# A change to a kernel

A Trainium2 kernel in Tile for eight cores. Each change is traced through the code before it is run; then its result is given, and at the end why.

## The inputs

From the reference program:

~~~python
kernel_name = 'mk_audio_tower_d1_tok_audfeat256_r4_027551'
~~~

The reference program's inputs, by name, type and shape, before any split over the cores:

~~~text
x: bfloat16 [128, 375, 64]
L0_tok_A_log: bfloat16 [3, 64, 64]
L0_tok_D: bfloat16 [3, 64]
L0_tok_W_dbc: bfloat16 [3, 129, 64]
L0_tok_W_dt: bfloat16 [3, 64, 1]
L0_tok_b_dt: bfloat16 [3, 64]
L0_attn_Lambda_re: bfloat16 [64]
L0_attn_Lambda_im: bfloat16 [64]
L0_attn_B: bfloat16 [64, 64, 2]
L0_attn_C: bfloat16 [64, 64, 2]
L0_attn_D: bfloat16 [64]
L0_attn_log_step: bfloat16 [64, 1]
L0_ffn_router_w: bfloat16 [32, 64]
L0_ffn_router_b: bfloat16 [32]
L0_ffn_W1: bfloat16 [32, 64, 16]
L0_ffn_b1: bfloat16 [32, 16]
L0_ffn_W2: bfloat16 [32, 16, 64]
L0_ffn_b2: bfloat16 [32, 64]
~~~

## The kernel

This version passes the check below. Parts that the changes do not touch are left out, as marked.

~~~python
import random
import ml_dtypes
import numpy as np
from concourse import mybir
BF = mybir.dt.bfloat16
F32 = mybir.dt.float32
F16 = mybir.dt.float16
I32 = mybir.dt.int32
ALU = mybir.AluOpType
ACT = mybir.ActivationFunctionType
AX = mybir.AxisListType
STEPS = (372, 186, 93)
UB = (16, 8, 8)
NU = (3, 2, 2)
NS = (4, 2, 2)
GATE = 60
MB = (7, 5, 5)
PRE = (1, 1, 1)
PLAN = dict(bonus=(50.0, 0.0, 0.0), jitter=0.0, seed=0, caps={"misc": 2, "u": 2, "y": 1, "H": 5, "h": 1})
PRE = (1, 1, 1)
CAPS = {"misc": 2, "u": 2, "y": 1, "H": 5, "h": 1}
PIECES = ((0, 8), (8, 11), (11, 12))
TWO_PI = 6.2831850
def input_shard_spec():
    return {"x": (("core_a", "core_b", "hbm"), None, None)}
def _consts():
    p = np.arange(128)
    t8, bp = (p // 8) % 8, p % 8
    cols = {}
    cols["ident"] = np.eye(128)
    cols["i2"] = (p[:, None] % 64 == np.arange(64)[None]).astype(float)
    cols["m8t"] = (t8[:, None] == np.arange(8)[None]).astype(float)
    cols["m8"] = (bp[:, None] == np.arange(8)[None]).astype(float)
    h = p // 64
    c = np.arange(64)
    ct, cb, ch = c // 16, (c // 2) % 8, c % 2
    cols["spair"] = 0.5 * ((t8[:, None] // 2 == ct) & (bp[:, None] == cb) & (h[:, None] == ch))
    c = np.arange(128)
    ct, cb, ch = c // 16, (c // 2) % 8, c % 2
    cols["sfull"] = 1.0 * ((t8[:, None] == ct) & (bp[:, None] == cb) & (h[:, None] == ch))
    cols["ones"] = np.ones((128, 128))
    c = np.arange(512)
    cols["ec"] = np.where(p[:, None] == c[None] // 16, -1e30, 0.0)
    cols["nio"] = np.broadcast_to(32.0 - np.arange(32)[None], (128, 32))
    cols["tt"] = np.broadcast_to(np.arange(96.0)[None], (128, 96))
    off, arrs, o = {}, [], 0
    for k, v in cols.items():
        off[k] = (o, v.shape[1])
        o += v.shape[1]
        arrs.append(v.astype(np.float32))
    return off, np.ascontiguousarray(np.concatenate(arrs, 1)).astype(ml_dtypes.bfloat16)
def kernel(tc, ins, outs):
    nc = tc.nc
    with tc.sbuf_pool(name="cst", bufs=1) as cst, tc.psum_pool(
        name="ps", bufs=1
    ) as ps:
        _body(tc, nc, ins, outs, cst, ps)
def _body(tc, nc, ins, outs, cst, ps):
    V, S, G, T = nc.vector, nc.scalar, nc.gpsimd, nc.tensor
    off, carr = _consts()
    x = ins["x"]
    ct = cst.tile([128, carr.shape[1]], BF, name="ct")
    cd = nc.inline_tensor(carr)
    def K(name, rows=128):
        o, n = off[name]
        return ct[0:rows, o : o + n]
    NXT = 47
    xr = cst.tile([128, NXT, 64], BF, name="xr")
    V.memset(xr[:, NXT - 1, :], 0.0)
    def load_x(eng, k):
        for h in range(2):
            eng.dma_start(
                out=xr[64 * h : 64 * h + 64, k, :],
                in_=x[8 * h : 8 * h + 8, 8 * k : 8 * k + 8, :].rearrange("b t e -> t b e"),
            )
    def load_x_rest(k0):
        xv = x[:, 0:368, :].rearrange("b (k t) e -> b t k e", t=8)
        for i in range(8):
            for h in range(2):
                nc.sync.dma_start(
                    out=xr[64 * h + 8 * i : 64 * h + 8 * i + 8, k0:46, :],
                    in_=xv[8 * h : 8 * h + 8, i, k0:46, :],
                )
        for h in range(2):
# ... lines 85 to 89 left out
    al = cst.tile([128, 3, 64], BF, name="al")
    wr = cst.tile([128, 3, 64], BF, name="wr")
    wd = cst.tile([1, 3, 64], BF, name="wd")
    wt = cst.tile([1, 3, 64], BF, name="wt")
    bd = cst.tile([128, 3], BF, name="bd")
    brow = cst.tile([128, 3, 64], BF, name="brow")
    V.memset(brow[:], 0.0)
    for h in range(2):
        nc.sync.dma_start(out=al[64 * h : 64 * h + 64, :, :], in_=ins["L0_tok_A_log"][:, :, :].rearrange("l e n -> e l n"))
    G.dma_start(out=ct[:], in_=cd[:, :])
    load_x(nc.sync, 0)
    load_x(nc.sync, 1)
    nc.sync.dma_start(out=wr[:], in_=ins["L0_tok_W_dbc"][:, 1:129, :].rearrange("l c e -> c l e"))
    G.dma_start(out=wd[:], in_=ins["L0_tok_W_dbc"][:, 0:1, :].rearrange("l c e -> c l e"))
    G.dma_start(out=wt[:], in_=ins["L0_tok_W_dt"][:, :, :].rearrange("l e c -> c l e"))
    for h in range(2):
        G.dma_start(out=brow[64 * h : 64 * h + 1, :, :], in_=ins["L0_tok_b_dt"][:, :].unsqueeze(0))
# ... lines 107 to 110 left out
    prm = cst.tile([128, 3], BF, name="prm")
    for h in range(2):
        for i, nm in enumerate(("L0_attn_Lambda_re", "L0_attn_Lambda_im")):
            nc.sync.dma_start(out=prm[64 * h : 64 * h + 64, i : i + 1], in_=ins[nm][:].unsqueeze(1))
        nc.sync.dma_start(out=prm[64 * h : 64 * h + 64, 2:3], in_=ins["L0_attn_log_step"][:, :])
    bt = cst.tile([64, 64, 2], BF, name="bt")
    cc = cst.tile([64, 64, 2], BF, name="cc")
    dd = cst.tile([64, 1], BF, name="dd")
    rw = cst.tile([32, 64], BF, name="rw")
    w1 = cst.tile([65, 512], BF, name="w1")
    w2 = cst.tile([128, 4, 64], BF, name="w2")
    b2w = cst.tile([32, 64], BF, name="b2w")
    rwt = cst.tile([65, 32], BF, name="rwt")
# ... lines 124 to 132 left out
    ident = K("ident")
    i2 = K("i2")
    def bank(i):
        return ps.tile([128, 512], F32, name=f"bank{i}")
    sc = cst.tile([128, 16], F32, name="sc")
    ang = cst.tile([128, 2, 96], F32, name="ang")
    angi = cst.tile([128, 2, 96], I32, name="angi")
    trig = cst.tile([128, 2, 96], F32, name="trig")
    cosT, sinT = trig[:, 0, :], trig[:, 1, :]
    ob = cst.tile([128, 12, 64], BF, name="ob")
    gat = [nc.dram_tensor(f"gat{i}", [128, 512 * (k1 - k0)], BF) for i, (k0, k1) in enumerate(PIECES[:-1])]
    gat.append(cst.tile([128, 64 * (STEPS[2] - 8 * PIECES[-1][0])], BF, name="gat"))
    with tc.issue_after(pre0.ins):
        with tc.sbuf_pool(name="wk", bufs=2) as wk, tc.sbuf_pool(name="mp", bufs=1) as mp:
            _main(**{k: v for k, v in locals().items()})
def _main(tc, nc, ins, outs, mp, wk, ps, V, S, G, T, K, xr, al, wr, wd, wt, bd, brow, prm, ang, angi, bt, cc, dd, rw, w1, w2, b2w, rwt,
          ident, i2, bank, sc, trig, NXT, ob, gat, **_):
    lre, lim, dl, r_, thn = (sc[:, i : i + 1] for i in range(5))
    cosT, sinT = trig[:, 0, :], trig[:, 1, :]
    bdf = mp.tile([128, 3], F32, name="bdf")
    G.tensor_copy(out=bdf[:], in_=bd[:])
    abf = mp.tile([128, 3, 64], BF, name="abf")
    HS = (slice(0, 64), slice(64, 128))
    S.activation(out=abf[:].rearrange("p l n -> p (l n)"), in_=al[:].rearrange("p l n -> p (l n)"), func=ACT.Exp)
    W = []
    def wu_piece(eng, wu, l, e0, e1):
        eng.tensor_tensor(
            out=wu[:, e0:e1, :],
            in0=abf[:, l, :].unsqueeze(1).to_broadcast([128, e1 - e0, 64]),
            in1=i2[:, e0:e1].unsqueeze(2).to_broadcast([128, e1 - e0, 64]),
            op=ALU.mult,
        )
    for l in range(3):
        wu = mp.tile([128, 64, 64], BF, name=f"wu{l}")
        wall = mp.tile([128, 192], BF, name=f"wall{l}")
        dup = mp.tile([128, 128], BF, name=f"dup{l}")
        p = bank(l)
        for hs in HS:
            T.matmul(p[hs, 0:64], lhsT=wd[:, l, :], rhs=wt[:, l, :], start=True, stop=True)
        for hs in HS:
            T.matmul(p[hs, 64:192], lhsT=wr[:, l, :], rhs=ident, start=True, stop=True)
        V.tensor_copy(out=wall[:], in_=p[:, 0:192])
        V.tensor_scalar(
            out=dup[:].rearrange("p (b e) -> p b e", b=2), in0=i2.unsqueeze(1).to_broadcast([128, 2, 64]),
            scalar1=bdf[:, l : l + 1], scalar2=0.5 if l < 2 else 1.0, op0=ALU.mult, op1=ALU.mult,
        )
        if l == 0:
            wu_piece(V, wu, 0, 0, 40)
            wu_piece(G, wu, 0, 40, 64)
        W.append((wu, wall[:, 0:64], wall[:, 64:192], dup))
    xT = [None] + [mp.tile([128, n * 64], BF, name=f"xT{l}") for l, n in ((1, 24), (2, 12))]
    x0t = {}
    for l, n in ((1, 186), (2, 93)):
        V.memset(xT[l][:, 8 * n :], 0.0)
    ct2 = [[mp.tile([128, 8, 8, 2], BF, name=f"ct2{l}_{i}") for i in range(NS[l])] for l in range(3)]
    xd = [[mp.tile([128, 8, 8, 2], BF, name=f"xd{l}_{i}") for i in range(NS[l])] for l in range(3)]
    for l in range(3):
        for tl in ct2[l] + xd[l]:
            V.memset(tl[:], 0.0)
    nblk = [(s + 7) // 8 for s in STEPS]
    sch = Sched()
    add = sch.add
    E = mybir.EngineType
    groups = [((0, 256), (256, 512)), ((0, 512),), ((0, 512),)]
    blk = [[dict() for _ in range(n)] for n in nblk]
    mt = [dict(), dict(), dict()]
    xav = [dict(), dict(), dict()]
    stepop = [dict(), dict(), dict()]
    brel = [dict(), dict(), dict()]
    aops = [dict(), dict(), dict()]
    ublk = [[dict() for _ in range((s + UB[l] - 1) // UB[l])] for l, s in enumerate(STEPS)]
    def xload(k0):
        ks = range(k0, min(k0 + 2, NXT))
        n = 64 * len(ks)
        st = {}
        def pe():
            st["p"] = bank(sch.bank)
            for i, k in enumerate(ks):
                for hs in HS:
                    T.matmul(st["p"][hs, 64 * i : 64 * i + 64], lhsT=xr[hs, k, :], rhs=i2[hs, :], start=True, stop=True)
        def ev():
            x0t[k0 // 2] = xt = wk.tile([128, 128], BF, name="xT0", bufs=4)
            if n < 128:
                V.memset(xt[:, n:], 0.0)
            S.activation(out=xt[:, 0:n], in_=st["p"][:, 0:n], func=ACT.Copy)
        vt = 8 * k0 - 40
        war = [brel[0][k0 - 7]] if k0 >= 8 else []
        o = add("PM", 66, war, pe, vt, acquire="misc", ni=8)
        o = add("A", 158, [o], ev, vt, release="misc")
        for k in ks:
            xav[0][k] = [o]
    def ufront(l, kb):
        wu, w2b, wbc, dup = W[l]
        ub = UB[l]
        N = 8 * ub
        sc_ = 2**l
        vt = sc_ * ub * kb - 14
        xv = lambda: x0t[kb][:] if l == 0 else xT[l][:, N * kb : N * kb + N]
        B = ublk[l][kb]
        subs = [k for k in range(kb * ub // 8, (kb + 1) * ub // 8) if k < nblk[l]]
        war = []
        if kb >= NU[l]:
            war = [stepop[l][ub * (kb - NU[l] + 1) - 2]]
        if kb >= 2:
            war.append(aops[l][kb - 2])
        xdep = [o for k in subs for o in xav[l][k]]
        def pe1():
            p = B["p"] = bank(sch.bank)
            for i, hs in enumerate(HS):
                T.matmul(p[hs, 0:N], lhsT=w2b[hs], rhs=xv()[hs], start=True, stop=False, skip_group_check=True)
            for hs in HS:
                T.matmul(p[hs, 0:N], lhsT=brow[hs, l, :], rhs=K("ones")[hs, 0:N], start=False, stop=True, skip_group_check=True)
        def abs_():
            B["sp"] = wk.tile([128, 128], F32, name="sp", bufs=3)
            S.activation(out=B["sp"][:, 0:N], in_=B["p"][:, 0:N], func=ACT.Abs)
        def exp_():
            S.activation(out=B["sp"][:, 0:N], in_=B["sp"][:, 0:N], func=ACT.Exp, scale=-1.0)
        def ln_():
            S.activation(out=B["sp"][:, 0:N], in_=B["sp"][:, 0:N], func=ACT.Ln, bias=1.0)
        def dT_():
            B["dT"] = wk.tile([128, N], BF, name=f"dT{l}")
            V.scalar_tensor_tensor(out=B["dT"][:], in0=B["p"][:, 0:N], scalar=0.0, in1=B["sp"][:, 0:N], op0=ALU.max, op1=ALU.add)
        def dxT_():
            B["dxT"] = wk.tile([128, N], BF, name=f"dxT{l}")
            G.tensor_mul(out=B["dxT"][:], in0=B["dT"][:], in1=xv())
        def swap_():
            B["pu"] = bank(sch.bank)
            for i, hs in enumerate(HS):
                T.matmul(B["pu"][HS[1 - i], 0:N], lhsT=i2[hs, :], rhs=B["dT"][hs], start=True, stop=True)
        def dTs_():
            B["dTs"] = wk.tile([128, N], BF, name=f"dTs{l}")
            S.activation(out=B["dTs"][:], in_=B["pu"][:, 0:N], func=ACT.Copy)
        o1 = add("PM", N * 1.03, xdep + war, pe1, vt, acquire="misc", ni=8)
        oa = add("A", 51 + N * 0.834, [o1], abs_, vt)
        oe = add("A", 94 + N * 0.834, [oa], exp_, vt)
        ol = add("A", 94 + N * 0.834, [oe], ln_, vt)
        od = add("V", 68 + N * 1.04, [ol], dT_, vt - 20, release="misc")
        B["dxT_op"] = add("G", 135 + N * 2, [od], dxT_, vt - 20)
        os_ = add("PS", N * 0.52, [od], swap_, vt, acquire="u", ni=4)
        ots = add("A", 51 + N * 0.834, [os_], dTs_, vt, release="u")
        for k in subs:
            sfront(l, k)
        ne = 512 // N
        ng = 64 // ne
        last = None
        for g in range(ng):
            def u1(lo, g=g):
                if lo == 0:
                    B[f"u{g}"] = bank(sch.bank)
                    if g == 0:
                        B["a"] = wk.tile([128, N, 64], F16, name=f"a{l}", bufs=NU[l])
                for i in range(lo, lo + ne // 2):
                    for j, hs in enumerate(HS):
                        T.matmul(B[f"u{g}"][HS[1 - j], N * i : N * i + N], lhsT=wu[hs, ne * g + i, :], rhs=B["dTs"][hs], start=True, stop=True)
            def ex(g=g):
                S.activation(
                    out=B["a"][:, :, ne * g : ne * g + ne].rearrange("p c e -> p e c"),
                    in_=B[f"u{g}"][:].rearrange("p (e c) -> p e c", e=ne),
                    func=ACT.Exp,
                    scale=-1.0,
                )
            v = vt + sc_ * g / 2
            o = add("PS", 133, [ots] + wuop[l] + ([last] if last else []), lambda f=u1: f(0), v, acquire="u", ni=2 * ne)
            o = add("PS", 133, [o], lambda f=u1: f(ne // 2), v, ni=2 * ne)
            last = o
            ox_ = add("A", 478, [o], ex, v, release="u")
        aops[l][kb] = ox_
    def sfront(l, k):
        wu, w2b, wbc, dup = W[l]
        sc_ = 2**l
        vt = sc_ * 8 * k - 12
        xv = lambda: x0t[k // 2][:, 64 * (k % 2) : 64 * (k % 2) + 64] if l == 0 else xT[l][:, 64 * k : 64 * k + 64]
        B = blk[l][k]
        kb, r = divmod(k, UB[l] // 8)
        U = ublk[l][kb]
        ns = NS[l]
        war = [stepop[l][8 * (k - ns + 1) - 1], brel[l][k - ns]] if k >= ns else []
        c2 = B["c2"] = ct2[l][k % ns]
        def pe2():
            p = B["p"] = bank(sch.bank)
            for hs in HS:
                T.matmul(p[hs, 64:192], lhsT=xv()[hs], rhs=wbc[hs, :], start=True, stop=True)
            for hs in HS:
                T.matmul(p[hs, 192:256], lhsT=U["dxT"][hs, 64 * r : 64 * r + 64], rhs=i2[hs, :], start=True, stop=True)
            for hs in HS:
                T.matmul(p[hs, 0:64], lhsT=wbc[hs, 64:128], rhs=xv()[hs], start=True, stop=True)
        def rw_():
            B["rw"] = wk.tile([128, 3, 64], BF, name=f"rw{l}", bufs=ns)
            S.activation(out=B["rw"][:].rearrange("p a e -> p (a e)"), in_=B["p"][:, 64:256], func=ACT.Copy)
        def c2_():
            for h, hs in enumerate(HS):
                S.activation(
                    out=c2[hs, :, :, h],
                    in_=B["p"][hs, 0:64].rearrange("p (t b) -> p t b", b=8),
                    func=ACT.Copy,
                    scale=0.5 if l < 2 else 1.0,
                )
        def cb_():
            junk = wk.tile([128, 64], BF, name="junk")
            B["cb"] = wk.tile([128, 1], F32, name=f"cb{l}")
            V.scalar_tensor_tensor(
                out=junk[:], in0=B["rw"][:, 0, :], scalar=1.0, in1=B["rw"][:, 1, :], op0=ALU.mult, op1=ALU.mult, accum_out=B["cb"][:]
            )
        def Bd_():
            B["Bd"] = wk.tile([128, 8, 64], BF, name=f"Bd{l}", bufs=ns)
            G.tensor_mul(
                out=B["Bd"][:],
                in0=B["rw"][:, 0:1, :].to_broadcast([128, 8, 64]),
                in1=K("m8t").unsqueeze(2).to_broadcast([128, 8, 64]),
            )
        def dxd_():
            B["dxd"] = wk.tile([128, 8, 64], BF, name=f"dxd{l}", bufs=ns)
            G.tensor_mul(
                out=B["dxd"][:],
                in0=B["rw"][:, 2:3, :].to_broadcast([128, 8, 64]),
                in1=K("m8").unsqueeze(2).to_broadcast([128, 8, 64]),
            )
        def w_():
            B["w"] = wk.tile([128, 2, 64], BF, name=f"w{l}", bufs=ns)
            G.tensor_scalar(
                out=B["w"][:], in0=B["rw"][:, 2:3, :].to_broadcast([128, 2, 64]), scalar1=B["cb"][:], scalar2=None, op0=ALU.mult
            )
        def xd_():
            for h, hs in enumerate(HS):
                G.tensor_copy(out=xd[l][k % ns][hs, :, :, h], in_=xv()[hs].rearrange("p (t b) -> p t b", b=8))
        o1 = add("PM", 137, xav[l][k] + war + [U["dxT_op"]], pe2, vt, acquire="misc", ni=12)
        orw = add("A", 211, [o1], rw_, vt)
        oc = add("A", 160, [o1, orw], c2_, vt, release="misc")
        oB = add("G", 995, [orw], Bd_, vt)
        oD = add("G", 995, [orw], dxd_, vt)
        ocb = add("V", 135, [orw], cb_, vt + 10)
        ow = add("G", 500, [ocb], w_, vt + 10)
        ox = add("G", 352, xav[l][k] + war, xd_, vt + 10)
        B["ops"] = dict(Bd=oB, dxd=oD, w=ow, c2=oc, xd=ox)
    def steps(l, t):
        k, i = divmod(t, 8)
        sc_ = 2**l
        vt = sc_ * t + 60 * l
        B = blk[l][k]
        t1 = t + 1
        k1 = t1 // UB[l]
        if t1 >= STEPS[l]:
            return
        mb = MB[l]
        r1 = t1 % UB[l]
        ng = len(groups[l])
        outs_ = []
        for gi, (lo, hi) in enumerate(groups[l]):
            key = (t, gi)
            n = hi - lo
            st = {}
            def outer(lo=lo, hi=hi, st=st):
                st["H"] = H = bank(sch.bank)
                for hs in HS:
                    T.matmul(
                        H[hs, 0 : hi - lo],
                        lhsT=B["Bd"][hs, i, :],
                        rhs=B["dxd"][hs].rearrange("p b e -> p (b e)")[:, lo:hi],
                        start=True,
                        stop=t == 0,
                        skip_group_check=True,
                    )
            def idm(lo=lo, hi=hi, st=st):
                for hs in HS:
                    T.matmul(st["H"][hs, 0 : hi - lo], lhsT=i2[hs, :], rhs=mt[l][t // 2][hs, t % 2, lo:hi], start=False, stop=True, skip_group_check=True)
            def mul(lo=lo, hi=hi, st=st, gi=gi):
                if (t1 % 2 == 0 or t1 == 1) and gi == 0:
                    mt[l][t1 // 2] = wk.tile([128, 2, 512], BF, name=f"m{l}", bufs=mb)
                a1 = ublk[l][k1]["a"]
                V.tensor_tensor(
                    out=mt[l][t1 // 2][:, t1 % 2, lo:hi],
                    in0=st["H"][:, 0 : hi - lo],
                    in1=a1[:, 8 * r1 : 8 * r1 + 8, :].rearrange("p b e -> p (b e)")[:, lo:hi],
                    op=ALU.mult,
                )
            prev = [stepop[l][(t - 1, gi)]] if t > 0 else []
            before = [stepop[l][(t - PRE[l], gi)]] if t >= PRE[l] else []
            o = add("PM", n * 0.513, before + [B["ops"]["Bd"], B["ops"]["dxd"]], outer, vt + sc_ * (PRE[l] - 1), acquire="H", ni=4, crit=l)
            if t > 0:
                o = add("PM", n * 0.513, prev + [o], idm, vt, ni=4, crit=l)
            deps = [o, aops[l][k1]]
            if gi == 0 and (t1 % 2 == 0 or t1 == 1):
                j = t1 // 2 - mb
                if j >= 0:
                    deps.append(brel[l][(2 * j + 1) // 8])
            elif gi > 0:
                deps.append(outs_[0])
            o = add("V", 602 if n == 512 else 335, deps, mul, vt, release="H", crit=l)
            stepop[l][(t, gi)] = o
            outs_.append(o)
        stepop[l][t] = outs_[-1]
    def burst(l, k):
        lo8, hi = 8 * k, min(8 * k + 8, STEPS[l])
        sc_ = 2**l
        vt = sc_ * (hi + 2)
        B = blk[l][k]
        n = 64 if l < 2 else 128
        ops = B["ops"]
        def c():
            y = B["y"] = bank(sch.bank)
            T.matmul(
                y[:, 0:n], lhsT=B["w"][:].rearrange("p a e -> p (a e)"), rhs=K("spair" if l < 2 else "sfull"),
                start=True, stop=False, skip_group_check=True,
            )
            xz, dup = xd[l][k % NS[l]], W[l][3]
            for s in range(2 if l < 2 else 1):
                rhs = xz[:, s::2, :, :] if l < 2 else xz[:]
                T.matmul(y[:, 0:n].rearrange("p (t b h) -> p t b h", b=8, h=2), lhsT=dup[:], rhs=rhs, start=False, stop=False, skip_group_check=True)
            for t in range(max(lo8, 1), hi):
                i = t % 8
                co = 16 * (i // 2 if l < 2 else i)
                for q in range(4):
                    T.matmul(
                        y[:, co + 4 * q : co + 4 * q + 4],
                        lhsT=mt[l][t // 2][:, t % 2, 128 * q : 128 * q + 128],
                        rhs=B["c2"][:, i, 2 * q : 2 * q + 2, :].rearrange("p a b -> p (a b)"),
                        start=False,
                        stop=t == hi - 1 and q == 3,
                        skip_group_check=True,
                    )
        ts = [t for t in range(max(lo8, 1), hi)]
        o = add("PC", 110 + 108 * len(ts), [ops["w"], ops["c2"], ops["xd"]] + [stepop[l][t - 1] for t in ts[-1:]], c, vt, acquire="y", ni=6 + 8 * len(ts))
        nt = hi - lo8
        if l < 2:
            nt //= 2
            def ev():
                for h, hs in enumerate(HS):
                    src = B["y"][hs, 0:64].rearrange("p (t q a b) -> p t q a b", q=4, a=2, b=2)[:, 0:nt, :, h, :]
                    dst = xT[l + 1][hs, 32 * k : 32 * k + 8 * nt].rearrange("p (t q b) -> p t q b", q=4, b=2)
                    S.activation(out=dst, in_=src, func=ACT.Copy)
            o = add("A", 156, [o], ev, vt, release="y")
            xav[l + 1].setdefault(k // 2, []).append(o)
        else:
            def ev():
                for h in range(2):
                    src = B["y"][HS[h], 0:128].rearrange("p (t q a b) -> p t q a b", q=4, a=2, b=2)[:, 0:nt, :, h, :]
                    dst = x3[HS[h], k % 4, 0:nt, :].rearrange("p t (b q a) -> p t q a b", b=2, q=4)[:, :, :, h, :]
                    S.activation(out=dst, in_=src, func=ACT.Copy)
            o = add("A", 210, [o] + ([rop[k - 4]] if k >= 4 else []), ev, vt, release="y")
            chunk(k, o)
        brel[l][k] = o
    lre, lim, dl, r_, thn = (sc[:, i : i + 1] for i in range(5))
    def trig_dl():
        S.activation(out=dl, in_=prm[:, 2:3], func=ACT.Exp)
    def trig_r():
        V.tensor_copy(out=sc[:, 0:2], in_=prm[:, 0:2])
        V.tensor_mul(out=thn, in0=lim, in1=dl)
        V.tensor_scalar(out=ang[:, 1, :], in0=K("tt"), scalar1=thn, scalar2=1.0 / (2.0 * np.pi), op0=ALU.mult, op1=ALU.mult)
        V.tensor_scalar(out=ang[:, 0, :], in0=ang[:, 1, :], scalar1=0.25, scalar2=None, op0=ALU.add)
        V.tensor_copy(out=angi[:], in_=ang[:])
        V.tensor_tensor(out=ang[:], in0=ang[:], in1=angi[:], op=ALU.subtract)
    def trig_sin():
        S.activation(out=r_, in_=lre, func=ACT.Exp, scale=dl)
        S.activation(out=trig[:], in_=ang[:], func=ACT.Sin, scale=TWO_PI)
        S.preload_act_table_set("natural_log_exp_and_others")
    wuop = [[], [], []]
    F = {}
    rop = {}
    scans, fins = {}, {}
    carry = {}
    def ft(name, shape, dt=F32, bufs=1):
        return wk.tile(shape, dt, name=name, bufs=bufs)
    x3 = mp.tile([128, 4, 8, 16], F32, name="x3")
    xnT2 = [mp.tile([65, 128], BF, name=f"xnT{i}") for i in range(2)]
    rm = mp.tile([128, 16, 8], F32, name="rm")
    i2f = mp.tile([128, 64], F32, name="i2f")
    bw = mp.tile([64, 2, 128], BF, name="bw")
    cw = mp.tile([128, 2, 64], BF, name="cw")
    dg = mp.tile([64, 64], BF, name="dg")
    df = mp.tile([64, 1], F32, name="df")
    bb = mp.tile([64, 4, 64], BF, name="bb")
    ccat = mp.tile([64, 2, 2, 64], BF, name="ccat")
# ... lines 505 to 508 left out
    G.memset(x3[:], 0.0)
    V.tensor_copy(out=i2f[:], in_=i2)
    def s5_weights(dep):
        lre, lim, dl, r_, thn = (sc[:, i : i + 1] for i in range(5))
# ... lines 513 to 516 left out
        st = {}
        def g1():
            G.tensor_mul(out=nre, in0=rr, in1=c1)
            G.tensor_scalar(out=nre, in0=nre, scalar1=-1.0, scalar2=None, op0=ALU.add)
            G.tensor_mul(out=nim, in0=rr, in1=s1)
            G.tensor_mul(out=t0, in0=lr, in1=lr)
            G.tensor_mul(out=t1, in0=li, in1=li)
            G.tensor_add(out=t0, in0=t0, in1=t1)
        def v1():
            V.reciprocal(out=inv, in_=t0)
        def g2():
            G.tensor_mul(out=fre, in0=nre, in1=lr)
            G.tensor_mul(out=t0, in0=nim, in1=li)
            G.tensor_add(out=fre, in0=fre, in1=t0)
            G.tensor_mul(out=fre, in0=fre, in1=inv)
            G.tensor_mul(out=fim, in0=nim, in1=lr)
            G.tensor_mul(out=t0, in0=nre, in1=li)
            G.tensor_sub(out=fim, in0=fim, in1=t0)
            G.tensor_mul(out=fim, in0=fim, in1=inv)
        def g3():
            b0 = ft("ta", [128, 128], bufs=2)
            b1 = ft("tb", [128, 128], bufs=2)
            bf = [b0[0:64, 0:64], b0[0:64, 64:128], b1[0:64, 0:64], b1[0:64, 64:128]]
            G.tensor_scalar(out=bf[0], in0=br, scalar1=fre, scalar2=None, op0=ALU.mult)
            G.tensor_scalar(out=bf[1], in0=bi, scalar1=fim, scalar2=None, op0=ALU.mult)
            G.tensor_scalar(out=bf[2], in0=bi, scalar1=fre, scalar2=None, op0=ALU.mult)
            G.tensor_scalar(out=bf[3], in0=br, scalar1=fim, scalar2=None, op0=ALU.mult)
            G.tensor_sub(out=bb[:, 0, :], in0=bf[0], in1=bf[1])
            G.tensor_add(out=bb[:, 1, :], in0=bf[2], in1=bf[3])
            G.tensor_copy(out=bb[:, 2, :], in_=bb[:, 1, :])
            G.tensor_sub(out=bb[:, 3, :], in0=bf[1], in1=bf[0])
        def g4():
            for i, (j, f) in enumerate(((0, 2.0), (1, -2.0), (1, -2.0), (0, -2.0))):
                G.tensor_scalar(out=ccat[:, i // 2, i % 2, :], in0=cc[:, :, j], scalar1=f, scalar2=None, op0=ALU.mult)
            G.tensor_copy(out=df[:], in_=dd[:])
            G.tensor_scalar(out=dg[:], in0=ident[0:64, 0:64], scalar1=df[:], scalar2=None, op0=ALU.mult)
        def g5():
            G.tensor_scalar(out=rm[:].rearrange("p b t -> p (b t)"), in0=ident[:, 0:1].to_broadcast([128, 128]), scalar1=0.0, scalar2=r_, op0=ALU.mult, op1=ALU.add)
            G.memset(rm[:, :, 0:1], 0.0)
        def pe():
            p = st["p"] = bank(sch.bank)
            for i in range(4):
                T.matmul(p[0:64, 64 * i : 64 * i + 64], lhsT=bb[:, i, :], rhs=ident[0:64, 0:64], start=True, stop=True)
        def pe2():
            p = st["p"]
            for i in range(2):
                T.matmul(p[:, 256 + 64 * i : 320 + 64 * i], lhsT=ccat[:, i, :, :].rearrange("p a b -> p (a b)"), rhs=ident[0:64, 0:64], start=True, stop=True)
            T.matmul(p[0:64, 384:416], lhsT=rw[:], rhs=ident[0:32, 0:32], start=True, stop=True)
        def cp():
            p = st["p"]
            S.activation(out=bw[:].rearrange("p a b -> p (a b)"), in_=p[0:64, 0:256], func=ACT.Copy)
            S.activation(out=cw[:].rearrange("p a b -> p (a b)"), in_=p[:, 256:384], func=ACT.Copy)
            S.activation(out=rwt[0:64, :], in_=p[0:64, 384:416], func=ACT.Copy)
        o = add("G", 900, [dep], g1, 50)
        o = add("V", 90, [o], v1, 50)
# ... lines 572 to 574 left out
        o5 = add("G", 500, [o], g5, 52)
        o = add("PC", 250, [o], pe, 52, acquire="y", ni=8)
        o = add("PC", 250, [o], pe2, 52, ni=6)
        o = add("A", 600, [o], cp, 52, release="y")
        return [o, o5]
    def chunk(k, evop):
        chunk_(k, evop)
        for i, (k0, k1) in enumerate(PIECES):
            if k == k1 - 1:
                gather(i)
    def chunk_(k, evop):
        C = {}
        vt = 2000 + k
        c2b = 2
        LK = "misc"
        def ln(src, dst_name):
            def bn():
                C["st"] = ft("lnst", [128, 6], bufs=2)
                C["mv"] = ft("lnmv", [128, 2], bufs=2)
                V.bn_stats(out=C["st"][:], in_=C[src][:])
                V.bn_aggr(out=C["mv"][:], in_=C["st"][:])
            def lnl():
                C["rs"] = ft("lnrs", [128, 1], bufs=2)
                S.activation(out=C["rs"][:], in_=C["mv"][:, 1:2], func=ACT.Ln, bias=eps)
            def lne():
                S.activation(out=C["rs"][:], in_=C["rs"][:], func=ACT.Exp, scale=-0.5)
            def ap():
                C[dst_name] = ft(dst_name, [128, 64], BF, c2b)
                V.tensor_scalar(out=C[dst_name][:], in0=C[src][:], scalar1=C["mv"][:, 0:1], scalar2=C["rs"][:], op0=ALU.subtract, op1=ALU.mult)
            return bn, lnl, lne, ap
        def seq(o, ops):
            for eng, dur, fn, kw in ops:
                o = add(eng, dur, o if isinstance(o, list) else [o], fn, vt, **kw)
            return o
        def R():
            C["p"] = bank(sch.bank)
            T.matmul(C["p"][:, 0:64], lhsT=x3[:, k % 4, :, :].rearrange("p t b -> p (t b)"), rhs=i2f[:], start=True, stop=True)
        def Rc():
            C["R"] = ft("Rk", [128, 64], bufs=c2b)
            S.activation(out=C["R"][:], in_=C["p"][:, 0:64], func=ACT.Copy)
        o = rop[k] = add("PC", 400, [evop, stepop[0][GATE]] + ([fins[k - 2]] if k >= 2 else []), R, vt, acquire=LK, ni=2)
        o = add("A", 104, [o], Rc, vt, release=LK)
        l1, l2, l3, l4 = ln("R", "un")
        def tr():
            C["p"] = bank(sch.bank)
            T.matmul(C["p"][0:64, 0:128], lhsT=C["un"][:], rhs=ident, start=True, stop=True)
        def trc():
            C["uT"] = ft("uT", [64, 128], BF, c2b)
            S.activation(out=C["uT"][:], in_=C["p"][0:64, 0:128], func=ACT.Copy)
        def Bu():
            C["p"] = bank(sch.bank)
            for i in range(2):
                T.matmul(C["p"][:, 128 * i : 128 * i + 128], lhsT=bw[:, i, :], rhs=C["uT"][:], start=True, stop=True)
        def tab(tb_):
            return tb_[:, 8 * k : 8 * k + 8]
        def rot():
            C["ta"] = ft("ta", [128, 128], bufs=2)
            C["tb"] = ft("tb", [128, 128], bufs=2)
            for i, (nm, tb_) in enumerate((("ta", cosT), ("tb", sinT))):
                V.tensor_tensor(
                    out=C[nm][:].rearrange("p (b t) -> p t b", t=8),
                    in0=C["p"][:, 128 * i : 128 * i + 128].rearrange("p (t b) -> p t b", b=16),
                    in1=tab(tb_).unsqueeze(2).to_broadcast([128, 8, 16]),
                    op=ALU.mult,
                )
        def zadd():
            C["zin"] = ft("zin", [128, 16, 8])
            V.tensor_tensor(out=C["zin"][:].rearrange("p b t -> p (b t)"), in0=C["ta"][:], in1=C["tb"][:], op=ALU.add)
            if k:
                V.scalar_tensor_tensor(
                    out=C["zin"][:, :, 0], in0=carry["z"][:, :, 7], scalar=sc[:, 3:4], in1=C["zin"][:, :, 0], op0=ALU.mult, op1=ALU.add
                )
        def scan():
            C["z"] = carry["z"] = ft("z", [128, 16, 8], bufs=2)
            fl = lambda t_: t_[:].rearrange("p b t -> p (b t)")
            V.tensor_tensor_scan(out=fl(C["z"]), data0=fl(rm), data1=fl(C["zin"]), initial=0.0, op0=ALU.mult, op1=ALU.add)
        def wab(nm, tb_, eng):
            def f():
                C[nm] = ft(nm, [128, 128], BF, c2b)
                eng.tensor_tensor(
                    out=C[nm][:].rearrange("p (t b) -> p b t", b=16),
                    in0=C["z"][:],
                    in1=tab(tb_).unsqueeze(1).to_broadcast([128, 16, 8]),
                    op=ALU.mult,
                )
            return f
        def X4p():
            C["p"] = bank(sch.bank)
            o_ = C["p"][:, 0:64]
            T.matmul(o_, lhsT=C["uT"][:], rhs=dg[:], start=True, stop=False)
            T.matmul(o_, lhsT=C["wa"][:], rhs=cw[:, 0, :], start=False, stop=False)
            T.matmul(o_, lhsT=C["wb"][:], rhs=cw[:, 1, :], start=False, stop=True)
        def X4():
            C["X4"] = ft("X4", [128, 64], bufs=c2b)
            V.tensor_tensor(out=C["X4"][:], in0=C["p"][:, 0:64], in1=C["R"][:], op=ALU.add)
        o = seq(
            o,
            [
# ... lines 673 to 675 left out
                ("V", 160, l4, {}),
                ("PC", 66, tr, dict(acquire=LK, ni=2)),
                ("A", 158, trc, dict(release=LK)),
            ],
        )
        o = seq(
            [o] + F["w"],
            [
                ("PC", 132, Bu, dict(acquire=LK, ni=4)),
                ("V", 400, rot, dict(release=LK)),
            ],
        )
        o = seq([o] + ([scans[k - 1]] if k else []), [("V", 280, zadd, {}), ("V", 330, scan, {})])
        scans[k] = o
        oa = add("V", 200, [o], wab("wa", cosT, V), vt)
        ob_ = add("G", 400, [o], wab("wb", sinT, G), vt)
        o = add("PC", 100, [oa, ob_], X4p, vt, acquire=LK, ni=6)
        o = add("V", 133, [o], X4, vt, release=LK)
        m1, m2, m3, m4 = ln("X4", "xn")
        def tr2():
            C["p"] = bank(sch.bank)
            T.matmul(C["p"][0:64, 0:128], lhsT=C["xn"][:], rhs=ident, start=True, stop=True)
        def tr2c():
            S.activation(out=xnT2[k % 2][0:64, :], in_=C["p"][0:64, 0:128], func=ACT.Copy)
        def lgp():
            C["p"] = bank(sch.bank)
            T.matmul(C["p"][:, 0:32], lhsT=xnT2[k % 2][:], rhs=rwt[:], start=True, stop=True)
        def route():
            lg = C["p"][:, 0:32]
            C["mx"] = ft("mx", [128, 2], bufs=2)
            eq = ft("eq", [128, 32], BF, 2)
            V.tensor_reduce(out=C["mx"][:, 0:1], in_=lg, axis=AX.X, op=ALU.max)
            V.scalar_tensor_tensor(out=eq[:], in0=lg, scalar=C["mx"][:, 0:1], in1=K("nio"), op0=ALU.is_equal, op1=ALU.mult)
            C["eq"] = eq
        def route2():
            V.tensor_reduce(out=C["mx"][:, 1:2], in_=C["eq"][:], axis=AX.X, op=ALU.max)
            C["noh"] = ft("noh", [128, 32], BF, c2b)
            V.tensor_scalar(out=C["noh"][:], in0=K("nio"), scalar1=C["mx"][:, 1:2], scalar2=None, op0=ALU.not_equal)
        def tr3():
            C["p"] = bank(sch.bank)
            T.matmul(C["p"][0:32, 0:128], lhsT=C["noh"][:], rhs=ident, start=True, stop=True)
        def tr3c():
            C["nohT"] = ft("nohT", [32, 128], BF, c2b)
            S.activation(out=C["nohT"][:], in_=C["p"][0:32, 0:128], func=ACT.Copy)
        def tr3d():
            C["ohT"] = ft("ohT", [32, 128], BF, c2b)
            S.activation(out=C["ohT"][:], in_=C["p"][0:32, 0:128], func=ACT.Identity, scale=-1.0, bias=1.0)
        def hp1():
            C["ph"] = bank(sch.bank)
            for q in range(4):
                T.matmul(
                    C["ph"][:, 128 * q : 128 * q + 128], lhsT=w1[:, 128 * q : 128 * q + 128], rhs=xnT2[k % 2][:],
                    start=q == 0, stop=False, skip_group_check=True,
                )
        def hp2():
            for q in range(4):
                T.matmul(
                    C["ph"][:, 128 * q : 128 * q + 128], lhsT=K("ec", 32)[:, 128 * q : 128 * q + 128], rhs=C["nohT"][:],
                    start=False, stop=True, skip_group_check=True,
                )
        def relu():
            C["h"] = ft("hT", [128, 512], BF, c2b)
            S.activation(out=C["h"][:], in_=C["ph"][:], func=ACT.Relu)
        def outp():
            C["p"] = bank(sch.bank)
            o_ = C["p"][:, 0:64]
            T.matmul(o_, lhsT=C["ohT"][:], rhs=b2w[:], start=True, stop=False)
            for q in range(4):
                T.matmul(o_, lhsT=C["h"][:, 128 * q : 128 * q + 128], rhs=w2[:, q, :], start=False, stop=q == 3)
        def fin():
            V.scalar_tensor_tensor(out=ob[:, k, :], in0=C["p"][:, 0:64], scalar=0.0, in1=C["X4"][:], op0=ALU.max, op1=ALU.add)
# ... lines 747 to 771 left out
    def gather(i):
        k0, k1 = PIECES[i]
        nt = min(8 * k1, STEPS[2]) - 8 * k0
        def f():
            ga = gat[i][:, :]
            with tc.collective(replica_groups=[list(range(8))], shared_outs=[ga], sems=1) as cx:
                rs = cx.sems[0]
                inc = 0
                for t0 in range(0, nt, 8):
                    n = min(8, nt - t0)
                    inc += cx.remote_dma_broadcast_einops(
                        ga[:, 64 * t0 : 64 * (t0 + n)].rearrange("p (t e) -> p t e", e=64),
                        ob[0 : 16 * n, k0 + t0 // 8, :],
                        remote_sem=rs,
                        repeat="R (t b) e -> S (R b) t e",
                        sizes=dict(t=n, b=16),
                        exact_deps=True,
                    )
                cx.wait_inc(rs, inc, acquire=[ga])
            nc.sync.dma_start(out=outs[0][:, 8 * k0 : 8 * k0 + nt, :].rearrange("b t e -> b (t e)"), in_=ga)
        add("G", 1100 + 40 * (k1 - k0), [fins[k1 - 1]], f, 2000 + k1)
# ... lines 793 to 815 left out
class Sched:
    LAT = {"PM": 250.0, "PS": 250.0, "PC": 250.0, "V": 140.0, "A": 190.0, "G": 190.0}
    SAME = {"PM": 0.0, "PS": 0.0, "PC": 0.0, "V": 70.0, "A": 140.0, "G": 70.0}
    PE = ("PM", "PS", "PC")
    def __init__(self):
        self.ops = []
        self.held = set()
    def add(self, eng, dur, deps, emit, vt, acquire=None, release=None, ni=0, crit=3):
        o = _Op(eng, dur, deps, emit, vt, acquire, release, len(self.ops), ni)
        o.crit = crit
        if release:
            todo = list(deps)
            while not (todo[0].acquire == release and todo[0] not in self.held):
                todo += todo.pop(0).deps
            o.hold = todo[0]
            self.held.add(o.hold)
        self.ops.append(o)
        return o
    def take(self, st):
        ready = [(f, i) for i, f in self.banks.items() if f <= st]
        i = max(ready)[1] if ready else min((f, i) for i, f in self.banks.items())[1]
        del self.banks[i]
        return i
    def give(self, i, t):
        self.banks[i] = t
    def run(self):
        for o, b in self.plan(**PLAN)[1]:
            self.bank = b
            o.emit()
    def plan(self, bonus, jitter, seed, caps):
        rnd = random.Random(seed)
        self.locks = {k: [0.0] * n for k, n in caps.items()}
        self.banks = {i: 0.0 for i in range(8)}
        free = {k: 0.0 for k in self.LAT}
        pe, mode, slots, block, end = 0.0, 0, 0, 0.0, 0.0
# ... lines 851 to 918 left out
class _Op:
    def __init__(self, eng, dur, deps, emit, vt, acquire, release, idx, ni):
        self.eng, self.dur, self.deps, self.emit, self.vt = eng, dur, deps, emit, vt
        self.acquire, self.release, self.idx, self.ni = acquire, release, idx, ni
        self.succ, self.ready, self.n, self.bank = [], 0.0, 0, None
~~~

## The check

Each version is built for the chip and then run in the instruction-level simulator with its race detector on. The run must end, and the outputs must be finite and agree with the reference within bounds. A version can fail by a data race, a semaphore race, a deadlock, NaN or inf, wrong values, a read of memory that it has not written, or a refusal by the build. The simulator fills memory that was never written with NaN and refuses most reads of bytes that still belong to an earlier tile. Tile gives a tile its slot at its first write; tiles of one tag take their slots in the order in which the code first writes them, while other ready work may be reordered; a deadlock over slots is found when the kernel is built.

## Change 1, to the kernel above

~~~diff
--- before.py
+++ after.py
@@ -1,6 +1,7 @@
 import random
 import ml_dtypes
 import numpy as np
+import concourse.bass as bass
 from concourse import mybir
 BF = mybir.dt.bfloat16
 F32 = mybir.dt.float32
@@ -15,10 +16,12 @@
 NS = (4, 2, 2)
 GATE = 60
 MB = (7, 5, 5)
+PQ = ("PM", "PS", "PS")
 PRE = (1, 1, 1)
-PLAN = dict(bonus=(50.0, 0.0, 0.0), jitter=0.0, seed=0, caps={"misc": 2, "u": 2, "y": 1, "H": 5, "h": 1})
+PLAN = dict(bonus=(60.0, 0.0, 0.0), jitter=0.0, seed=0, caps={"misc": 2, "u": 3, "y": 1, "H": 4, "h": 1})
+PQ = ("PM", "PS", "PS")
 PRE = (1, 1, 1)
-CAPS = {"misc": 2, "u": 2, "y": 1, "H": 5, "h": 1}
+CAPS = {"misc": 2, "u": 3, "y": 1, "H": 4, "h": 1}
 PIECES = ((0, 8), (8, 11), (11, 12))
 TWO_PI = 6.2831850
 def input_shard_spec():
@@ -35,9 +38,11 @@
     c = np.arange(64)
     ct, cb, ch = c // 16, (c // 2) % 8, c % 2
     cols["spair"] = 0.5 * ((t8[:, None] // 2 == ct) & (bp[:, None] == cb) & (h[:, None] == ch))
+    hx = h ^ (t8 % 2)
+    cols["spairx"] = 0.5 * ((t8[:, None] // 2 == ct) & (bp[:, None] == cb) & (hx[:, None] == ch))
     c = np.arange(128)
     ct, cb, ch = c // 16, (c // 2) % 8, c % 2
-    cols["sfull"] = 1.0 * ((t8[:, None] == ct) & (bp[:, None] == cb) & (h[:, None] == ch))
+    cols["sfullx"] = 1.0 * ((t8[:, None] == ct) & (bp[:, None] == cb) & (hx[:, None] == ch))
     cols["ones"] = np.ones((128, 128))
     c = np.arange(512)
     cols["ec"] = np.where(p[:, None] == c[None] // 16, -1e30, 0.0)
@@ -49,6 +54,10 @@
         o += v.shape[1]
         arrs.append(v.astype(np.float32))
     return off, np.ascontiguousarray(np.concatenate(arrs, 1)).astype(ml_dtypes.bfloat16)
+def _view(a, off, dims):
+    return bass.AP(a.tensor, a.offset + off, [list(a.ap[0])] + dims)
+def _halves(a, h):
+    return _view(a, h, [[32, 4], [17 - 2 * h, 2], [2, 8]])
 def kernel(tc, ins, outs):
     nc = tc.nc
     with tc.sbuf_pool(name="cst", bufs=1) as cst, tc.psum_pool(
@@ -236,6 +245,21 @@
         if kb >= 2:
             war.append(aops[l][kb - 2])
         xdep = [o for k in subs for o in xav[l][k]]
+        if l:
+            xodd = lambda: xT[l][:, N * kb : N * kb + N].rearrange("p (j r b) -> p j r b", r=2, b=8)[:, :, 1, :]
+            def xswap():
+                B["px"] = bank(sch.bank)
+                for i, hs in enumerate(HS):
+                    T.matmul(
+                        B["px"][HS[1 - i], 0 : N // 2].rearrange("p (j b) -> p j b", b=8), lhsT=i2[hs, :], rhs=xodd()[hs], start=True, stop=True
+                    )
+            def xback():
+                S.activation(out=xodd(), in_=B["px"][:, 0 : N // 2].rearrange("p (j b) -> p j b", b=8), func=ACT.Copy)
+            o = add("PS", N * 0.26, xdep, xswap, vt, acquire="misc", ni=4)
+            o = add("A", 60 + N * 0.417, [o], xback, vt, release="misc")
+            xdep = [o]
+            for k in subs:
+                xav[l][k] = xdep
         def pe1():
             p = B["p"] = bank(sch.bank)
             for i, hs in enumerate(HS):
@@ -268,8 +292,11 @@
         ol = add("A", 94 + N * 0.834, [oe], ln_, vt)
         od = add("V", 68 + N * 1.04, [ol], dT_, vt - 20, release="misc")
         B["dxT_op"] = add("G", 135 + N * 2, [od], dxT_, vt - 20)
-        os_ = add("PS", N * 0.52, [od], swap_, vt, acquire="u", ni=4)
-        ots = add("A", 51 + N * 0.834, [os_], dTs_, vt, release="u")
+        if l == 0:
+            os_ = add("PS", N * 0.52, [od], swap_, vt, acquire="u", ni=4)
+            ots = add("A", 51 + N * 0.834, [os_], dTs_, vt, release="u")
+        else:
+            ots = od
         for k in subs:
             sfront(l, k)
         ne = 512 // N
@@ -283,7 +310,7 @@
                         B["a"] = wk.tile([128, N, 64], F16, name=f"a{l}", bufs=NU[l])
                 for i in range(lo, lo + ne // 2):
                     for j, hs in enumerate(HS):
-                        T.matmul(B[f"u{g}"][HS[1 - j], N * i : N * i + N], lhsT=wu[hs, ne * g + i, :], rhs=B["dTs"][hs], start=True, stop=True)
+                        T.matmul(B[f"u{g}"][HS[1 - j if l == 0 else j], N * i : N * i + N], lhsT=wu[hs, ne * g + i, :], rhs=B["dTs" if l == 0 else "dT"][hs], start=True, stop=True)
             def ex(g=g):
                 S.activation(
                     out=B["a"][:, :, ne * g : ne * g + ne].rearrange("p c e -> p e c"),
@@ -292,8 +319,8 @@
                     scale=-1.0,
                 )
             v = vt + sc_ * g / 2
-            o = add("PS", 133, [ots] + wuop[l] + ([last] if last else []), lambda f=u1: f(0), v, acquire="u", ni=2 * ne)
-            o = add("PS", 133, [o], lambda f=u1: f(ne // 2), v, ni=2 * ne)
+            o = add("PS" if l == 0 else "PM", 133, [ots] + wuop[l] + ([last] if last else []), lambda f=u1: f(0), v, acquire="u", ni=2 * ne)
+            o = add("PS" if l == 0 else "PM", 133, [o], lambda f=u1: f(ne // 2), v, ni=2 * ne)
             last = o
             ox_ = add("A", 478, [o], ex, v, release="u")
         aops[l][kb] = ox_
@@ -322,14 +349,14 @@
         def c2_():
             for h, hs in enumerate(HS):
                 S.activation(
-                    out=c2[hs, :, :, h],
-                    in_=B["p"][hs, 0:64].rearrange("p (t b) -> p t b", b=8),
+                    out=_halves(c2[hs, :, :, :], h) if l else c2[hs, :, :, h],
+                    in_=B["p"][hs, 0:64].rearrange("p (j r b) -> p j r b", r=2, b=8) if l else B["p"][hs, 0:64].rearrange("p (t b) -> p t b", b=8),
                     func=ACT.Copy,
                     scale=0.5 if l < 2 else 1.0,
                 )
         def cb_():
             junk = wk.tile([128, 64], BF, name="junk")
-            B["cb"] = wk.tile([128, 1], F32, name=f"cb{l}")
+            B["cb"] = wk.tile([128, 1], F32, name=f"cb{l}", bufs=ns + 1)
             V.scalar_tensor_tensor(
                 out=junk[:], in0=B["rw"][:, 0, :], scalar=1.0, in1=B["rw"][:, 1, :], op0=ALU.mult, op1=ALU.mult, accum_out=B["cb"][:]
             )
@@ -354,7 +381,10 @@
             )
         def xd_():
             for h, hs in enumerate(HS):
-                G.tensor_copy(out=xd[l][k % ns][hs, :, :, h], in_=xv()[hs].rearrange("p (t b) -> p t b", b=8))
+                if l:
+                    G.tensor_copy(out=_halves(xd[l][k % ns][hs, :, :, :], h), in_=xv()[hs].rearrange("p (j r b) -> p j r b", r=2, b=8))
+                else:
+                    G.tensor_copy(out=xd[l][k % ns][hs, :, :, h], in_=xv()[hs].rearrange("p (t b) -> p t b", b=8))
         o1 = add("PM", 137, xav[l][k] + war + [U["dxT_op"]], pe2, vt, acquire="misc", ni=12)
         orw = add("A", 211, [o1], rw_, vt)
         oc = add("A", 160, [o1, orw], c2_, vt, release="misc")
@@ -383,9 +413,9 @@
             st = {}
             def outer(lo=lo, hi=hi, st=st):
                 st["H"] = H = bank(sch.bank)
-                for hs in HS:
+                for j, hs in enumerate(HS):
                     T.matmul(
-                        H[hs, 0 : hi - lo],
+                        H[HS[j if l == 0 else 1 - j], 0 : hi - lo],
                         lhsT=B["Bd"][hs, i, :],
                         rhs=B["dxd"][hs].rearrange("p b e -> p (b e)")[:, lo:hi],
                         start=True,
@@ -393,8 +423,8 @@
                         skip_group_check=True,
                     )
             def idm(lo=lo, hi=hi, st=st):
-                for hs in HS:
-                    T.matmul(st["H"][hs, 0 : hi - lo], lhsT=i2[hs, :], rhs=mt[l][t // 2][hs, t % 2, lo:hi], start=False, stop=True, skip_group_check=True)
+                for j, hs in enumerate(HS):
+                    T.matmul(st["H"][HS[j if l == 0 else 1 - j], 0 : hi - lo], lhsT=i2[hs, :], rhs=mt[l][t // 2][hs, t % 2, lo:hi], start=False, stop=True, skip_group_check=True)
             def mul(lo=lo, hi=hi, st=st, gi=gi):
                 if (t1 % 2 == 0 or t1 == 1) and gi == 0:
                     mt[l][t1 // 2] = wk.tile([128, 2, 512], BF, name=f"m{l}", bufs=mb)
@@ -407,9 +437,9 @@
                 )
             prev = [stepop[l][(t - 1, gi)]] if t > 0 else []
             before = [stepop[l][(t - PRE[l], gi)]] if t >= PRE[l] else []
-            o = add("PM", n * 0.513, before + [B["ops"]["Bd"], B["ops"]["dxd"]], outer, vt + sc_ * (PRE[l] - 1), acquire="H", ni=4, crit=l)
+            o = add(PQ[l], n * 0.513, before + [B["ops"]["Bd"], B["ops"]["dxd"]], outer, vt + sc_ * (PRE[l] - 1), acquire="H", ni=4, crit=l)
             if t > 0:
-                o = add("PM", n * 0.513, prev + [o], idm, vt, ni=4, crit=l)
+                o = add(PQ[l], n * 0.513, prev + [o], idm, vt, ni=4, crit=l)
             deps = [o, aops[l][k1]]
             if gi == 0 and (t1 % 2 == 0 or t1 == 1):
                 j = t1 // 2 - mb
@@ -431,7 +461,7 @@
         def c():
             y = B["y"] = bank(sch.bank)
             T.matmul(
-                y[:, 0:n], lhsT=B["w"][:].rearrange("p a e -> p (a e)"), rhs=K("spair" if l < 2 else "sfull"),
+                y[:, 0:n], lhsT=B["w"][:].rearrange("p a e -> p (a e)"), rhs=K(("spair", "spairx", "sfullx")[l]),
                 start=True, stop=False, skip_group_check=True,
             )
             xz, dup = xd[l][k % NS[l]], W[l][3]
~~~

### Trace

1. The diff, in order.
   - Import of bass.
   - `PQ`, and `PLAN`/`CAPS`: u 2→3, H 5→4, bonus 50→60.
   - Constants: "spairx" added, "sfull" replaced by "sfullx".
   - `_view`/`_halves`: hand-built access patterns.
   - `ufront`: for l≥1 new `xswap` (PSUM "misc", 32 columns) and `xback` (writes odd columns of `xT[l]`). `swap_`/`dTs_` only for l=0. u matmuls read `dT` and write `HS[j]` for l≥1, now labelled "PM".
   - `c2_`, `xd_`: output through `_halves`. Tag `cb{l}`: bufs 2→ns+1.
   - `outer`/`idm`: output half `1-j` for l≥1, queue label `PQ[l]`.
   - `burst`: new rhs constant for `w`.

2. Layout question: does each half hold the same real batch half wherever two operands meet? At l=1, t=0, `outer` takes rows of half j and writes `H[HS[1-j]]`, so real half h lies in physical half 1-h. `mul` forms `mt[1]` there with column t1=1 of `a`. That column comes from odd column 1 of `xT`, exchanged by `xswap`/`xback`, through `pe1`, `dT`, and u matmuls that keep the half (`HS[j]`). Both are swapped.
   At t=1, `Bd[hs,1]`, `dxd[hs]` and `mt[0][hs,1]` are all swapped, and the output goes to `1-j`, hence real position, matching unswapped column 2 of `a`. At a middle step t=7→t1=8, the input is odd and swapped, the output unswapped, and column 0 of the next block even. Blocks have 8 steps (`UB`=8 for l≥1), so parity in the block equals parity of t. Last, l=2, t=91→92: unswapped again. Consistent.

3. `_halves` arithmetic. Strides of [8,8,2] are 16, 2, 1. The address is h + 32j + r(17-2h) + 2b. For r=0 it gives t=2j, slot h. For r=1 it gives h+17-2h = 16+(1-h): t=2j+1, slot 1-h. Largest: h=0, j=3, r=1, b=7: 96+17+14=127, inside 128. Dim 0 is kept from `a.ap[0]` and later dims stay in the row, which the Trainium skill's SBUF page demands. Shapes [64,4,2,8] agree with the "(j r b)" input. Slots never written keep the zeros of `V.memset(tl[:], 0.0)`, since the pattern is the same for every k.

4. `burst` contracts 128 partitions. For odd t, `mt` physical half p holds real half 1-p, and `c2` puts that half's C in slot 1-p. Right column. `xd` odd steps do the same with `dup`, whose weights are equal in both halves (i2 and `bdf` repeat). For `w`, row (h,t8,bp) has real half `h ^ (t8 % 2)`, which is `hx`. spairx has 64 columns for l=1 (n=64, factor 0.5), sfullx 128 for l=2 (n=128, factor 1.0). The evacuation then sees real labels as before. No wrong-value path here.

5. Are weights half-symmetric, so that exchanged data meets the same numbers? `al` is loaded to both halves, `brow` has a row at 0 and 64, `wall` comes from matmuls written to both `hs`. Yes.

6. `xswap` reads: block kb of l=1 is columns 64kb..64kb+63, written by bursts 2kb and 2kb+1 of l=0 (32k..32k+31). `xdep` holds both evacuations. Last block kb=23: burst 46 covers steps 368..371, nt=2, columns 1472..1487, and 1488..1535 come from the memset. For l=2: l=1 burst 23, nt=1, columns 736..743, memset from 744. Nothing unwritten is read.

7. In-place write: can anyone read odd columns of `xT` unswapped? Readers are `pe1`, `dxT_`, `pe2` and `xd_`. `xdep = [o]` precedes `pe1`, and `xav[l][k] = xdep` is set before `sfront(l, k)`. All are therefore emitted after `xback`, and Tile orders them by data. `xback` itself follows `xswap` through the PSUM tile.

8. PSUM. `xswap` writes two different halves of one bank, one row tile each: different quadrants, so the row-tile collision in the Trainium skill's PSUM page does not arise. `outer` and `idm` for one output half both use row tile j, so the accumulating pair stays in one row tile. `start=True` clears only the quadrants written, and halves are separate quadrants. An output of 512 fp32 is one bank.

9. `dT` now lives until the u matmuls instead of `swap_`, in 2 slots. `dT(kb)` is written after `pe1(kb)`, whose `war` includes `aops[l][kb-2]`, the last `ex`; by `last` it follows every u matmul of kb-2. Reader `dxT_` of kb-2 precedes the step in `war` through pe2, rw and `dxd`. Slots close. `a{l}`: for NU=2, `stepop[8(kb-1)-2]` is the last `mul` reading block kb-2, since t1=8(kb-1)-1.

10. `cb{l}`: `cb(k)` follows `rw(k)`, which waits on `brel[k-ns]`, which needs `w(k-ns)`. At most ns live plus one, and there are ns+1 slots. That removes dependence on emission order. Other tags under the changed plan: `xT0` with 4 slots waits on `brel[0][k0-7]`; steps there need burst k0-8 through the `mt` rule (j = t1//2-7), hence `xd` of k0-8. `sp`, 3 slots, lives within a "misc" hold, at most 2.

11. Bank locks. Sum of misc, u, y, H is 2+3+1+4=10, as 2+2+1+5 was, against 8 banks; how `plan` handles an empty set is left out. H needs at most two (l=0) plus one plus one = 4, because `outer` waits on `stepop[(t-1, gi)]`. An H held while waiting for `aops` leaves four banks, and misc and u holders are released by chains acquiring nothing else. The release search for `xback` finds `xswap` with acquire "misc" at once; `od` walks ol, oe, oa, o1. For `ex` it walks to the first u op. No cycle shown.

12. Space: `ct` grows 128 bytes per partition and `cb` a few small slots, while `dTs1`, `dTs2` vanish. Whether left-out lines name "sfull" cannot be seen; printed use is only in `burst`. Operands: bf16 lhsT and rhs, ScalarE reading PSUM and writing SBUF, GpSimd only in SBUF. Legal.

13. Weighing: no fault follows from printed lines. The riskiest new access is the in-place `xback` on `xT`, closed by `xav[l][k] = xdep` before `sfront`. Next is the hand-built pattern, closed by its sum of 127. What remains is the unseen planner with new caps. The forecast is that it passes.

Verdict before the run: it passes the check (chance of passing: 82 in 100).

### Result

The version passed the check.

## Why change 1 passed

A near version deadlocked:

~~~text
concourse.bass_interp.DeadlockException: Deadlock detected!
Tile cb0_883 (needed by I-884, InstTensorScalarPtr from kernel.py::360) is waiting for a slot of tag 'cb0' (without tag= or offset=, a tile's tag is its name) of pool 'wk' (bufs=2); all of that tag's slots are held by cb0_592, cb0_602.
Tile bank1_892 (needed by I-893, InstMatmult from kernel.py::417) is waiting for a slot of tag 'bank1' (without tag= or offset=, a tile's tag is its name) of pool 'ps' (bufs=1); all of that tag's slots are held by bank1_861.
If the tiles on a line above must be live at the same time, raise bufs= for their tag or give some of them another tag.
[cut]
~~~

From that version to this one:

~~~diff
--- before.py
+++ after.py
@@ -19,5 +19,5 @@
 PQ = ("PM", "PS", "PS")
 PRE = (1, 1, 1)
-PLAN = dict(bonus=(70.0, 0.0, 0.0), jitter=0.0, seed=0, caps={"misc": 2, "u": 3, "y": 1, "H": 4, "h": 1})
+PLAN = dict(bonus=(60.0, 0.0, 0.0), jitter=0.0, seed=0, caps={"misc": 2, "u": 3, "y": 1, "H": 4, "h": 1})
 PQ = ("PM", "PS", "PS")
 PRE = (1, 1, 1)
@@ -357,5 +357,5 @@
         def cb_():
             junk = wk.tile([128, 64], BF, name="junk")
-            B["cb"] = wk.tile([128, 1], F32, name=f"cb{l}")
+            B["cb"] = wk.tile([128, 1], F32, name=f"cb{l}", bufs=ns + 1)
             V.scalar_tensor_tensor(
                 out=junk[:], in0=B["rw"][:, 0, :], scalar=1.0, in1=B["rw"][:, 1, :], op0=ALU.mult, op1=ALU.mult, accum_out=B["cb"][:]
~~~

The easiest place to break is the tag `cb{l}`. `cb_` writes it on the Vector engine and `w_` reads it later on GpSimd. Emission order comes from the planner under `PLAN`, and this change alters `PLAN`.

At l=0, where ns is 4, no printed planner dependency ties `cb_` of block k to the release of the `cb` two blocks back; at l=1 and l=2, where ns is 2, `brel[l][k - ns]` does. The printed edges only give this: `pe2` of block k waits on `brel[l][k - ns]`, and that burst needs `ops["w"]` of k-ns. So up to ns values can be live, four at l=0, against the default two slots of pool `wk`. `bufs=ns + 1` gives 5 slots at l=0 and 3 at l=1 and l=2, which covers every order those edges allow.

The near version kept two slots. Its message shows `cb0_883` waiting while `cb0_592` and `cb0_602` hold both. `bank1_892` also waits, for `bank1_861`; likely its release sits behind the blocked Vector work, but the message is cut. The deciding rule, from the message, is that tiles of one tag that must be live together need as many `bufs`, or some of them need another tag.

The bonus 70→60 also changes the order. Whether either edit alone would pass was not run. The half-swapping is kept right by `xav[l][k] = xdep` and `17 - 2 * h`.

On a chip. No chip run of this version is shown, and a pass in the simulator leaves that open.

The trace in hindsight. The forecast was right. Step 10 decided it: it closed the `cb` slots through `brel[k-ns]`. Its count is off: "At most ns live plus one" should be at most ns, since `w(k-ns)` is required first; the extra slot is spare.

Step 2 says "`mul` forms `mt[1]` there"; at t1=1 the code writes `mt[0][:, 1]`, as the same step later reads.

Step 4's "`bdf` repeat" rests on the left-out load of `bd`. Steps 11 and 12 leave the planner and any unseen use of "sfull" open; the pass settles both for this plan. Step 13 ranks `xback` and the access pattern as riskiest, while the near version failed on `cb`.

To carry over. When a change alters the planned emission order, count for each rotating tag how many tiles the dependency edges allow to be live between writer and last reader, and compare that with its `bufs`.
